# A change to a kernel

A Trainium2 kernel in raw Bass. Each change is traced through the code before it is run; then its result is given, and at the end why.

## The inputs

The reference program's inputs, by name, type and shape:

~~~text
x: float32 [16, 256, 256]
itok_B_0_6: int32 [16]
L0_cond_down_w: float32 [8, 256, 128]
L0_cond_down_b: float32 [8, 128]
L0_cond_up_w: float32 [8, 128, 256]
L0_cond_up_b: float32 [8, 256]
L0_cond_ln_g: float32 [8, 256]
L0_cond_ln_b: float32 [8, 256]
L0_ffn_gate_w: float32 [256, 8]
L0_ffn_gate_b: float32 [8]
L0_ffn_sh_w1: float32 [256, 1024]
L0_ffn_sh_b1: float32 [1024]
L0_ffn_sh_w2: float32 [1024, 256]
L0_ffn_sh_b2: float32 [256]
L0_ffn_ew1: float32 [8, 256, 1024]
L0_ffn_eb1: float32 [8, 1024]
L0_ffn_ew2: float32 [8, 1024, 256]
L0_ffn_eb2: float32 [8, 256]
~~~

## The kernel

This version passes the check below. Parts that the changes do not touch are left out, as marked.

~~~python
import itertools
from contextlib import ExitStack
import concourse.bass as bass
from concourse import mybir
F32 = mybir.dt.float32
F16 = mybir.dt.float16
I32 = mybir.dt.int32
U32 = mybir.dt.uint32
ALU = mybir.AluOpType
ACT = mybir.ActivationFunctionType
AX = mybir.AxisListType
B, S, D = 16, 256, 256
NE, I = 8, 1024
P = 128
NP = B // 2
TS = 256
NF = 2 * B * S // TS
NX = NF - 1 + NE
CAP = B * S + TS
ROWS = NE * CAP + TS
RH = 2 * D + 8
EXPMASK = 0x7F800000
TINY = 1e-30
NOWHERE = 1 << 20
NM = NE + 4
FIRST = -7
NS = 4 * NP
def base(p):
    return 7 * p // 2 + FIRST
def at(s, o):
    return [p for p in range(NP) if s - base(p) == o]
UNITS = [(NE, 0), (NE, 1)] + [(e, m) for e in range(NE) for m in range(2)]
NU = len(UNITS)
EARLY = 4
START = [-6, -2, 24, 27]
PACE = 8
def early(s, d):
    return [u for u in range(EARLY) if s == START[u] + d]
def late(n, c, d):
    return [u for u in range(EARLY, NU) if 4 * n + c - PACE * (u - EARLY) == d]
def adaln_moe(nc, x, xt, ids, wpack, vecs, gnb, gate_w, gate_b, w1, w2, b1, b2, out):
    ctx = ExitStack()
    with ctx:
        def sb(name, shape, dt):
            return ctx.enter_context(nc.sbuf_tensor(name, shape, dt))
        def sem(name):
            return ctx.enter_context(nc.semaphore(name))
        xs_d = nc.dram_tensor("xs_rows", (ROWS, RH // 2), I32, kind="Internal").ap()
        wreg = sb("wreg", [P, NE * 4096], F32)
        hf = sb("hf", [P, 4, 512], F32)
        hh = sb("hh", [P, 2, 4096], F16)
        hl = sb("hl", [P, 2, 4096], F16)
        stage = sb("stage", [P, 2, 2048], F32)
        xT16 = sb("xT16", [P, 3, 2048], F16)
        b2w = sb("b2w", [P, 2, 2, D], F32)
        b2t = sb("b2t", [P, 3, D], F32)
        b2s = sb("b2s", [P, D], F32)
        prm = sb("prm", [P, NE + 1, 16], F32)
        prme = sb("prme", [P, 3, 16], F32)
        ident = sb("ident", [P, P], F32)
        b1t = sb("b1t", [P, NE + 1, 8], F32)
        mxa = sb("mxa", [P, NM], F32)
        sm = sb("sm", [P, 20], F32)
        xgm = sb("xgm", [P, 6, 2, 4], F32)
        wsel = sb("wsel", [P, 4, 3, 2], F32)
        etab = sb("etab", [1, 4 * NX + NE], I32)
        we = wreg[:, :].bitcast(F16)
        weu = we.rearrange("p (e m h n) -> p e m h n", e=NE, m=2, h=2)
        wsh = weu[:, NE - 1, :, :, :]
        def carve(first, end, *sizes):
            ends = list(itertools.accumulate(sizes, initial=first))
            assert ends[-1] <= end, (ends[-1], end)
            return [wreg[:, a:a + n] for a, n in zip(ends, sizes)]
        SLOT = [4096 * i for i in range(NE + 1)]
        xT_, wpk_, zT_, st_, mv_, rs_, gnb_t, gw_, gwh_, gb, mxs, mxd, onesf, idt_, ones_, tri_, half = carve(
            SLOT[2], SLOT[3], 1536, 1540, 512, 24, 16, 48, 32, 16, 16, NE, NM, NM, P, B, 64, 64, 4)
        ups_, gbs_, Mp_, r_iota, base_, Lg_, MX_, EX_, ix_, MQ_, PQ_, pos_, rw_, mgs = carve(
            SLOT[3], SLOT[4], 768, 2048, 64, NE, 16, 64, 64, 64, 64, 128, 64, 24, 32, 4)
        yb_, k_iota, e_iota, j_iota, ltri_, t0_, t3_, zpad_, ge_ = carve(
            SLOT[4], 19408, 2048, NX, NE, 16, 64, 5 * NE, 2 * NX, RH, 128)
        xr_, acc_ = carve(19408, SLOT[7], 3120, 6144)
        tg_, = carve(SLOT[3] + 3500, SLOT[4], NX * NE)
        xT = xT_.rearrange("p (s n) -> p s n", s=3)
        wpk = wpk_[:, 0:1539].rearrange("p (s n) -> p s n", s=3)
        zT = zT_.rearrange("p (s n) -> p s n", s=2)
        st = st_.rearrange("p (i a) -> p i a", a=6)
        mv = mv_.rearrange("p (r i a) -> p r i a", r=2, a=2)
        rs = rs_.rearrange("p (r k i) -> p r k i", r=2, k=6)
        gw = gw_.rearrange("p (k e) -> p k e", k=2)
        gwh = gwh_.bitcast(F16).rearrange("p (k n) -> p k n", k=2)
        idt = idt_[0:1, :].bitcast(I32)
        ups = ups_.rearrange("p (s d) -> p s d", s=3)
        gbs = gbs_.rearrange("p (s q d) -> p s q d", s=4, q=2)
        yb = yb_.rearrange("p (r b n) -> p r b n", r=2, b=2)
        ones, tri = ones_.bitcast(F16), tri_.bitcast(F16)
        Mp = Mp_.bitcast(F16).rearrange("p (r k e) -> p r k e", r=2, e=NE)
        base16 = base_.bitcast(F16)[0:1, 0:32].rearrange("p (i e) -> p i e", e=NE)
        Lg, MX, EX = (a.rearrange("p (r i e) -> p r i e", r=2, e=NE) for a in (Lg_, MX_, EX_))
        ix8 = ix_.bitcast(U32).rearrange("p (r i e) -> p r i e", r=2, e=NE)
        MQ = MQ_.rearrange("p (r i q e) -> p r i q e", r=2, q=2, e=NE)
        PQ = PQ_.rearrange("p (i q e) -> p i q e", q=2, e=NE)
        pos = pos_.bitcast(I32).rearrange("p (r i q) -> p r i q", r=3, q=2)
        rw = rw_.rearrange("p (k i) -> p k i", i=4)
        xr = xr_.bitcast(F16).rearrange("p (r i n) -> p r i n", r=3, n=RH)
        acc = acc_.rearrange("p (r i d) -> p r i d", r=6, d=D)
        zpad = zpad_.bitcast(F16).rearrange("p (j n) -> p j n", j=2)
        ltri = ltri_[0:1, :].rearrange("p (a b) -> p a b", b=NE)
        t0 = t0_[0:1, :].rearrange("p (k e) -> p k e", e=NE)
        t3 = t3_[0:1, :].rearrange("p (k n) -> p k n", n=NX)
        ge = ge_[0:1, :].rearrange("p (a b) -> p a b", b=16)
        tg = tg_[0:1, :].rearrange("p (a b) -> p a b", b=NE)
        H = [ctx.enter_context(nc.psum_tensor(f"H{i}", [P, 512], F32)) for i in range(4)]
        Y = [ctx.enter_context(nc.psum_tensor(f"Y{i}", [P, 512], F32)) for i in range(2)]
        U = ctx.enter_context(nc.psum_tensor("U", [P, 512], F32))
        Z = ctx.enter_context(nc.psum_tensor("Z", [P, 512], F32))
        XS, XI, XM = sm[:, 0:1], sm[:, 1:2], sm[:, 2:3]
        HI_, TMP, WI, HB = sm[:, 3:4], sm[:, 4:5], sm[:, 5:6], sm[:, 6:7]
        XN, GM, TMP2 = sm[:, 7:8], sm[:, 8:9], sm[:, 9:10]
        small_max = sm[0:NM, 10:11]
        GS, GI, LS = sm[:, 11:12], sm[:, 14:15], sm[:, 15:16]
        M = H[3]
        LG = M[:, 0:64].rearrange("p (i n) -> p i n", i=4)
        RANK = M[:, 64:96].rearrange("p (i e) -> p i e", e=NE)
        COUNT = M[:, 96:104]
        def bound(u):
            return (M if u < 2 else U)[:, 0:P]
        def part(u):
            return sm[:, 16 + u % 2:17 + u % 2]
        def scale_of(u):
            return sm[:, 12 + u % 2:13 + u % 2]
        def unit_dst(u):
            ex, m = UNITS[u]
            return wsh[:, m, :, :] if ex == NE else weu[:, ex, m, :, :]
        def xT16_of(p):
            return xT16[:, p % 3, :].rearrange("p (a t) -> p a t", a=4)
        def xTe_of(n):
            return xT16[:, (0, 0, 2)[n % 3], (n % 3 == 1) * 1024:(n % 3 == 1) * 1024 + 1024].rearrange("p (a t) -> p a t", a=4)
        b2f = xT16[:, 1, 0:1024].bitcast(F32).rearrange("p (j d) -> p j d", j=2)
        hhw = hh[:, 1, 2048:3072].bitcast(F32).rearrange("p (j d) -> p j d", j=2)
        hlw = hl[:, 1, 2048:3072].bitcast(F32).rearrange("p (j d) -> p j d", j=2)
        def yo_of(n):
            return (hhw, hlw)[n % 2]
        def acc_of(b):
            return acc[:, b // 2 % 6, 2 * (b % 2):2 * (b % 2) + 2, :]
        def yb_of(b):
            return yb[:, b // 2 % 2, b % 2, :]
        def bc(ap, shape):
            return ap.broadcast_to(shape)
        d_small, d_ids, d_sc, d_add, d_pad = (sem("d_" + n) for n in ("small", "ids", "sc", "add", "pad"))
        d_b2s = sem("d_b2s")
        d_x = [sem(f"d_x{i}") for i in range(12)]
        d_xT, d_wp, d_up = ([sem(f"d_{n}{i}") for i in range(3)] for n in ("xT", "wp", "up"))
        d_gb = [sem(f"d_gb{i}") for i in range(4)]
        d_tr = [sem(f"d_tr{i}") for i in range(3)]
        d_row = [sem(f"d_row{i}") for i in range(3)]
        d_out = [sem(f"d_out{i}") for i in range(6)]
        d_st = [sem(f"d_st{i}") for i in range(2)]
        d_xe, d_b2 = ([sem(f"d_{n}{i}") for i in range(3)] for n in ("xe", "b2"))
        d_me = [sem(f"d_me{i}") for i in range(6)]
        p_mxr, p_mxb, p_sum, p_cnt = (sem("p_" + n) for n in ("mxr", "mxb", "sum", "cnt"))
        p_z, p_up, p_lg, p_rank, p_h, p_y = (sem("p_" + n) for n in ("z", "up", "lg", "rank", "h", "y"))
        pe_h, pe_y = sem("pe_h"), sem("pe_y")
        a_z, a_n, a_xh, a_ex, a_g, a_hh, a_sum, a_high = (sem("a_" + n) for n in ("z", "n", "xh", "ex", "g", "hh", "sum", "high"))
        ae_g, ae_prm, ae_b2 = sem("ae_g"), sem("ae_prm"), sem("ae_b2")
        v_own = sem("v_own")
        v_mxs, v_mxd, v_xs, v_gate, v_const, v_zpad = (sem("v_" + n) for n in ("mxs", "mxd", "xs", "gate", "const", "zpad"))
        v_y, v_rs, v_t, v_xl, v_L, v_M, v_sc, v_pos, v_meta = (sem("v_" + n) for n in ("y", "rs", "t", "xl", "L", "M", "sc", "pos", "meta"))
        v_lo, v_acc, v_scale, v_low, v_ptab, v_etab = (sem("v_" + n) for n in ("lo", "acc", "scale", "low", "ptab", "etab"))
        ve_lo, v_yo, v_sel = (sem("v_" + n) for n in ("elo", "yo", "sel"))
        q_set, q_ident, q_tri, q_iota = (sem("q_" + n) for n in ("set", "ident", "tri", "iota"))
        q_xb, q_xn, q_acc, q_tok, q_b2 = (sem("q_" + n) for n in ("xb", "xn", "acc", "tok", "b2"))
        q_root, v_var = sem("q_root"), sem("v_var")
        out_rows = out.rearrange("b s d -> (b s) d")
        def scattered(eng):
            for i in range(3):
                eng.wait_ge(d_row[i], 16 * 8 * len(range(i, NP, 3)))
        def stored(eng):
            for i in range(6):
                eng.wait_ge(d_out[i], 32 * len(range(i, NP, 6)))
        def stage_source(u):
            ex, m = UNITS[u]
            dst = stage[:, u % 2, :]
            if m == 0:
                return w1[ex].rearrange("(k p) n -> p k n", p=P), dst.rearrange("p (k n) -> p k n", k=2)
            return w2[ex].rearrange("(k p) n -> p k n", p=P), dst.rearrange("p (k n) -> p k n", k=8)
        def sync_program(sp):
            def load_x(b):
                if b >= 12:
                    sp.wait_ge(d_out[b // 2 % 6], 32)
                sp.dma_start(acc_of(b), x[b].rearrange("(j p) d -> p j d", p=P)).then_inc(d_x[b % 12], 16)
            def load_xT(b):
                if b >= 3:
                    sp.wait_ge(p_z, b - 2)
                sp.dma_start(xT[:, b % 3, :], xt[b].rearrange("p k n -> p (k n)")).then_inc(d_xT[b % 3], 16)
            def load_adapter(b):
                if b >= 3:
                    sp.wait_ge(p_up, b - 2)
                    sp.wait_ge(q_xb, b - 2)
                r = sp.value_load(idt[0:1, b:b + 1], min_val=0, max_val=NE - 1)
                sp.dma_start(wpk[:, b % 3, :], wpack[bass.ds(r, 1), :, :].rearrange("a p n -> p (a n)")).then_inc(d_wp[b % 3], 16)
                sp.dma_start(ups[:, b % 3, :], vecs[bass.ds(r, 1), 0:D].broadcast_to([P, D])).then_inc(d_up[b % 3], 16)
            def load_gb(b):
                if b >= 4:
                    sp.wait_ge(q_xn, b - 3)
                r = sp.value_load(idt[0:1, b:b + 1], min_val=0, max_val=NE - 1)
                sp.dma_start(gbs[:, b % 4, :, :].rearrange("p q d -> p (q d)"), vecs[bass.ds(r, 1), D:3 * D].broadcast_to([P, 2 * D])).then_inc(d_gb[b % 4], 16)
            def turn_rows(p):
                sp.wait_ge(v_xl, p + 1)
                if p >= 3:
                    sp.wait_ge(p_h, 8 * (p - 2))
                    sp.wait_ge(p_lg, p - 2)
                for i in range(4):
                    sp.dma_start_transpose(xT16_of(p)[:, :, i * P:(i + 1) * P], xr[:, p % 3, i, 0:2 * D]).then_inc(d_tr[p % 3], 16)
            def load_stage(u):
                if u >= 2:
                    sp.wait_ge(v_low, u - 1)
                src, dst = stage_source(u)
                sp.dma_start(dst, src).then_inc(d_st[u % 2], 16)
            def store_out(b):
                sp.wait_ge(v_acc, b + 1)
                sp.dma_start(out[b].rearrange("(j p) d -> p j d", p=P), acc_of(b)).then_inc(d_out[b // 2 % 6], 16)
            def pad(e):
                r = sp.value_load(etab[0:1, 4 * NX + e:4 * NX + e + 1], min_val=0, max_val=ROWS - TS)
                sp.dma_start(xs_d[bass.ds(r, TS), :].rearrange("(j p) n -> p j n", p=P), zpad[:, :, :].bitcast(I32)).then_inc(d_pad, 16)
            def load_rows(n):
                if n == 0:
                    scattered(sp)
                    sp.wait_ge(d_pad, 16 * (NE + 1))
                if n < 3:
                    sp.wait_ge(p_h, 8 * (NP - 1))
                    sp.wait_ge(p_lg, NP - 1)
                else:
                    sp.wait_ge(pe_h, 4 * (n - 2))
                r = sp.value_load(etab[0:1, NX + n:NX + n + 1], min_val=0, max_val=ROWS - TS)
                sp.dma_start_transpose(xTe_of(n), xs_d[bass.ds(r, TS), 0:D].bitcast(F16)).then_inc(d_xe[n % 3], 16)
                if n >= 6:
                    sp.wait_ge(d_add, 32 * (n - 5))
                sp.dma_start(xgm[:, n % 6, :, :], xs_d[bass.ds(r, TS), D:RH // 2].bitcast(F32).rearrange("(j p) d -> p j d", p=P)).then_inc(d_me[n % 6], 16)
                if n >= 3:
                    sp.wait_ge(q_b2, 3 * (n - 2))
                e = sp.value_load(etab[0:1, n:n + 1], min_val=0, max_val=NE - 1)
                sp.dma_start(b2t[:, n % 3, :], b2[bass.ds(e, 1), :].broadcast_to([P, D])).then_inc(d_b2[n % 3], 16)
            sp.dma_start(idt[:, :], ids.rearrange("(a b) -> a b", a=1)).then_inc(d_ids, 16)
            load_xT(0)
            sp.wait_ge(d_ids, 16)
            load_adapter(0)
            load_x(0)
            load_xT(1)
            load_adapter(1)
            load_x(1)
            load_gb(0)
            load_gb(1)
            load_xT(2)
            load_adapter(2)
            load_x(2)
            load_x(3)
            for s in range(FIRST, NS):
                for p in at(s, -2):
                    if p >= 2:
                        load_x(2 * p)
                        load_x(2 * p + 1)
                    for b in range(max(3, 2 * p), 2 * p + 2):
                        load_xT(b)
                        load_adapter(b)
                for p in at(s, -1):
                    if p:
                        load_gb(2 * p)
                        load_gb(2 * p + 1)
                for p in at(s, 6):
                    turn_rows(p)
                if s >= 6 and s % 2 == 0:
                    store_out((s - 6) // 2)
                for u in range(2, EARLY):
                    if s == START[u] - 1:
                        load_stage(u)
                if s == 0:
                    sp.wait_ge(v_zpad, 1)
                    sp.dma_start(xs_d[NE * CAP:ROWS, :].rearrange("(j p) n -> p j n", p=P), zpad[:, :, :].bitcast(I32)).then_inc(d_pad, 16)
                    sp.dma_start(b2s[:, :], b2[NE:NE + 1, :].broadcast_to([P, D])).then_inc(d_b2s, 16)
                if s == 26:
                    sp.wait_ge(v_ptab, 1)
                    for e in range(NE):
                        pad(e)
                if s == 27:
                    sp.wait_ge(v_etab, 1)
                if s == 30:
                    for n in range(2):
                        load_rows(n)
            load_stage(EARLY)
            for b in range(B - 3, B):
                store_out(b)
            for n in range(NX + 1):
                if n + 2 < NX:
                    load_rows(n + 2)
                for c in range(4):
                    for u in late(n, c, -8):
                        load_stage(u)
            sp.wait_ge(d_add, 32 * NX)
        def gpsimd_program(pool):
            pool.memset(ident[:, :], 0.0).then_inc(q_set, 1)
            pool.memset(ones[:, :], 1.0).then_inc(q_set, 1)
            pool.memset(onesf[:, :], 1.0).then_inc(q_set, 1)
            pool.memset(half[:, :], -0.5).then_inc(q_set, 1)
            pool.wait_ge(q_set, 4)
            pool.affine_select(out=ident[:, :], in_=ident[:, :], compare_op=ALU.not_equal, fill=1.0, base=0,
                               pattern=[[-1, P]], channel_multiplier=1).then_inc(q_ident, 1)
            pool.affine_select(out=tri[:, :], in_=ones[:, :], compare_op=ALU.is_gt, fill=0.0, base=0,
                               pattern=[[1, P]], channel_multiplier=-1).then_inc(q_tri, 1)
            pool.iota(t3_[:, 0:NX].bitcast(I32), pattern=[[1, NX]], base=0, channel_multiplier=0).then_inc(q_iota, 1)
            def xb(b):
                pool.wait_ge(d_up[b % 3], 16 * (b // 3 + 1))
                pool.wait_ge(d_x[b % 12], 16 * (b // 12 + 1))
                if b >= 4:
                    pool.wait_ge(v_xl, b // 2 - 1)
                    pool.wait_ge(q_acc, b - 3)
                    pool.wait_ge(a_xh, b // 2 - 1)
                pool.tensor_tensor(yb_of(b).rearrange("p (j d) -> p j d", j=2), acc_of(b),
                                   bc(ups[:, b % 3, :].unsqueeze(1), [P, 2, D]), ALU.add).then_inc(q_xb, 1)
            def root(p):
                pool.wait_ge(v_var, p + 1)
                pool.tensor_tensor(rs[:, p % 2, 1, :], rs[:, p % 2, 0, :], half[:, :], ALU.pow).then_inc(q_root, 1)
            def rows(b):
                pool.wait_ge(v_t, b + 1)
                y = yb_of(b).rearrange("p (j d) -> p j d", j=2)
                pool.tensor_tensor(y, y, bc(gbs[:, b % 4, 1:2, :], [P, 2, D]), ALU.add).then_inc(q_xn, 1)
            def residual(b):
                pool.wait_ge(q_xn, b + 1)
                pool.tensor_tensor(acc_of(b), acc_of(b), yb_of(b).rearrange("p (j d) -> p j d", j=2), ALU.add).then_inc(q_acc, 1)
            def tokens(p):
                if p >= 3:
                    pool.wait_ge(d_row[p % 3], 16 * 8 * (p // 3))
                pool.iota(xr[:, p % 3, :, 2 * D + 6:RH].bitcast(I32), pattern=[[P, 4], [0, 1]], base=512 * p, channel_multiplier=1).then_inc(q_tok, 1)
            def scatter(p, i):
                pool.wait_ge(v_pos, p + 1)
                pool.wait_ge(v_meta, p + 1)
                pool.wait_ge(v_xl, p + 1)
                pool.wait_ge(q_tok, p + 1)
                for q in range(2):
                    pool.indirect_dma_start(xs_d, bass.IndirectOffsetOnAxis(pos[:, p % 3, i, q:q + 1], 0), xr[:, p % 3, i, :].bitcast(I32), None).then_inc(d_row[p % 3], 16)
            for s in range(FIRST, NS):
                for p in at(s, 11):
                    scatter(p, 2)
                    scatter(p, 3)
                for p in at(s, 3):
                    root(p)
                for p in at(s, 5):
                    rows(2 * p)
                    rows(2 * p + 1)
                for p in at(s, 0):
                    xb(2 * p)
                for p in at(s, 1):
                    xb(2 * p + 1)
                for p in at(s, 6):
                    residual(2 * p)
                    residual(2 * p + 1)
                    tokens(p)
                for p in at(s, 10):
                    scatter(p, 0)
                    scatter(p, 1)
            def weigh_bias(n):
                pool.wait_ge(v_sel, n + 1)
                pool.wait_ge(d_b2[n % 3], 16 * (n // 3 + 1))
                if n >= 2:
                    pool.wait_ge(v_yo, n - 1)
                for j in range(2):
                    pool.tensor_scalar(b2w[:, n % 2, j, :], b2t[:, n % 3, :], wsel[:, n % 4, 0, j:j + 1], None, ALU.mult).then_inc(q_b2, 1)
                pool.wait_ge(q_b2, 3 * n + 2)
                pool.wait_ge(ae_b2, 2 * n + 2)
                pool.tensor_tensor(b2w[:, n % 2, :, :], b2w[:, n % 2, :, :], b2f[:, :, :], ALU.add).then_inc(q_b2, 1)
            def add_rows(n):
                pool.wait_ge(v_yo, n + 1)
                if n:
                    pool.wait_ge(d_add, 32 * n)
                for j in range(2):
                    pool.indirect_dma_start(out_rows, bass.IndirectOffsetOnAxis(xgm[:, n % 6, j, 3:4].bitcast(I32), 0), yo_of(n)[:, j, :],
                                            None, bounds_check=B * S - 1, oob_is_err=False, compute_op=ALU.add).then_inc(d_add, 16)
            weigh_bias(0)
            stored(pool)
            for n in range(1, NX):
                weigh_bias(n)
                add_rows(n - 1)
            add_rows(NX - 1)
        def scalar_program(act):
            def load_shared(m):
                src, dst = stage_source(m)
                act.dma_start(dst, src).then_inc(d_st[m], 16)
            for dst, src in ((gnb_t[:, :], gnb.rearrange("t e (a c) -> (t e a) c", c=32)),
                             (b1t[:, :, :], b1),
                             (gw[:, :, :], gate_w.rearrange("(k p) e -> p k e", p=P)),
                             (gb[:, :], gate_b.rearrange("(a e) -> a e", a=1).broadcast_to([P, NE]))):
                act.dma_start(dst, src, allow_slow_non_contiguous=True).then_inc(d_small, 16)
            load_shared(0)
            def relu(b):
                act.wait_ge(p_z, b + 1)
                if b >= 2:
                    act.wait_ge(p_up, b - 1)
                act.activation(zT[:, b % 2, :], Z[:, 0:256], ACT.Relu, bias=wpk[:, b % 3, 512:513]).then_inc(a_z, 1)
            def norm(p):
                act.wait_ge(v_rs, p + 1)
                r = rs[:, p % 2, :, :]
                for i in range(4):
                    y = yb[:, p % 2, i // 2, i % 2 * D:(i % 2 + 1) * D]
                    act.activation(y, y, ACT.Identity, bias=r[:, 5, i:i + 1], scale=r[:, 4, i:i + 1]).then_inc(a_n, 1)
            def high_rows(p):
                act.wait_ge(q_xn, 2 * p + 2)
                act.wait_ge(v_xs, 1)
                if p >= 3:
                    act.wait_ge(d_row[p % 3], 16 * 8 * (p // 3))
                    act.wait_ge(d_tr[p % 3], 16 * 4 * (p // 3))
                act.activation(xr[:, p % 3, :, 0:D], yb[:, p % 2, :, :].rearrange("p b (j d) -> p (b j) d", j=2), ACT.Copy, scale=XS).then_inc(a_xh, 1)
            def exps(p):
                act.wait_ge(v_sc, p + 1)
                act.activation(EX[:, p % 2, :, :], EX[:, p % 2, :, :], ACT.Exp).then_inc(a_ex, 1)
            def unit_out_free(u):
                ex, m = UNITS[u]
                if m == 0 and ex == 2:
                    act.wait_ge(v_xl, NP)
                    act.wait_ge(q_acc, B)
                    act.wait_ge(p_up, B)
                    act.wait_ge(v_etab, 1)
                    act.wait_ge(d_pad, 16 * (NE + 1))
                    scattered(act)
                if m == 0 and ex == 4:
                    stored(act)
                if m == 0 and ex == NE - 1:
                    act.wait_ge(p_y, B)
            def unit_sums(u):
                unit_out_free(u)
                act.wait_ge(d_st[u % 2], 16 * (u // 2 + 1))
                if u >= 2:
                    act.wait_ge(p_sum, u - 1)
                act.activation(unit_dst(u)[:, 0, :], stage[:, u % 2, :], ACT.Abs, accum_out=part(u)).then_inc(a_sum, 1)
            def unit_high(u):
                act.wait_ge(a_sum, u + 1)
                act.wait_ge(v_scale, u + 1)
                act.activation(unit_dst(u)[:, 0, :], stage[:, u % 2, :], ACT.Copy, scale=scale_of(u)).then_inc(a_high, 1)
            def gelu(t, c):
                g = 8 * t + c
                pr = prm[:, NE, :]
                act.wait_ge(p_h, g + 1)
                act.wait_ge(v_scale, 1)
                if g >= 4:
                    act.wait_ge(v_lo, (g - 4) // 2 + 1)
                act.activation(hf[:, g % 4, :], H[g % 3][:, :], ACT.Gelu_apprx_tanh, bias=pr[:, c:c + 1], scale=pr[:, 8:9]).then_inc(a_g, 1)
            def high_h(t, q):
                pr = prm[:, NE, :]
                g = 8 * t + 2 * q
                act.wait_ge(a_g, g + 2)
                if t >= 2:
                    act.wait_ge(p_y, 2 * (t - 1))
                act.activation(hh[:, t % 2, q * 1024:(q + 1) * 1024], hf[:, g % 4:g % 4 + 2, :].rearrange("p a n -> p (a n)"), ACT.Copy, scale=pr[:, 9:10]).then_inc(a_hh, 1)
            for s in range(FIRST, NS):
                t, q = s // 4, s % 4
                if s >= 0:
                    gelu(t, 2 * q)
                    gelu(t, 2 * q + 1)
                    high_h(t, q)
                for p in at(s, 0):
                    relu(2 * p)
                for p in at(s, 1):
# ... lines 461 to 490 left out
            def first_bias(n):
                act.wait_ge(v_sel, n + 1)
                if n:
                    act.wait_ge(q_b2, 3 * n)
                else:
                    act.wait_ge(d_b2s, 16)
                for j in range(2):
                    act.activation(b2f[:, j, :], b2s[:, :], ACT.Copy, scale=wsel[:, n % 4, 2, j:j + 1]).then_inc(ae_b2, 1)
# ... lines 499 to 508 left out
        def vector_program(dve):
            own = itertools.count(1)
            def pow2(src, inverse, scale, tmp=TMP):
                dve.tensor_scalar(tmp.bitcast(I32), src.bitcast(I32), EXPMASK, None, ALU.bitwise_and).then_inc(v_own, 1)
                dve.wait_ge(v_own, next(own))
                dve.tensor_scalar(inverse, tmp, TINY, 2.0 ** -14, ALU.max, ALU.mult).then_inc(v_own, 1)
                dve.wait_ge(v_own, next(own))
                return dve.reciprocal(scale, inverse)
# ... lines 517 to 550 left out
            def gate_halves():
                pow2(mxa[:, NE + 3:NE + 4], GI, GS, TMP2).then_inc(v_own, 1)
                dve.wait_ge(v_own, next(own))
                dve.tensor_scalar(LS, GI, XI, None, ALU.mult).then_inc(v_own, 1)
                next(own)
                dve.tensor_scalar(gwh[:, :, 0:NE], gw[:, :, :], GS, None, ALU.mult).then_inc(v_own, 1)
                dve.wait_ge(v_own, next(own))
                dve.scalar_tensor_tensor(gwh[:, :, NE:2 * NE], gw[:, :, :], GS, gwh[:, :, 0:NE], ALU.mult, ALU.subtract).then_inc(v_gate, 1)
            def constants():
                dve.tensor_scalar(base16[:, :, :], bc(k_iota[0:1, 0:NE].unsqueeze(1), [1, 4, NE]), float(CAP), None, ALU.mult).then_inc(v_own, 1)
                next(own)
                dve.tensor_scalar(e_iota[0:1, :], k_iota[0:1, 0:NE], float(CAP), None, ALU.mult).then_inc(v_own, 1)
                next(own)
                dve.tensor_scalar(j_iota[0:1, :], k_iota[0:1, 0:16], float(TS), None, ALU.mult).then_inc(v_own, 1)
                dve.wait_ge(v_own, next(own))
                dve.tensor_tensor(ltri, bc(k_iota[0:1, 0:NE].unsqueeze(2), [1, NE, NE]), bc(k_iota[0:1, 0:NE].unsqueeze(1), [1, NE, NE]),
                                  ALU.is_ge).then_inc(v_const, 1)
# ... lines 568 to 584 left out
            def unit_low(u):
                dve.wait_ge(a_high, u + 1)
                dve.scalar_tensor_tensor(unit_dst(u)[:, 1, :], stage[:, u % 2, :], scale_of(u), unit_dst(u)[:, 0, :],
                                         ALU.mult, ALU.subtract).then_inc(v_low, 1)
# ... lines 589 to 602 left out
            def variances(p, n):
                dve.wait_ge(v_own, n)
                dve.tensor_scalar(rs[:, p % 2, 0, :], mv[:, p % 2, :, 1], 1e-5, None, ALU.add).then_inc(v_var, 1)
            def roots(p):
                m, r = mv[:, p % 2, :, :], rs[:, p % 2, :, :]
                dve.wait_ge(q_root, p + 1)
                dve.scalar_tensor_tensor(r[:, 2, :], r[:, 1, :], -0.5, r[:, 0, :], ALU.mult, ALU.mult).then_inc(v_own, 1)
                dve.wait_ge(v_own, next(own))
                dve.tensor_tensor(r[:, 3, :], r[:, 2, :], r[:, 1, :], ALU.mult).then_inc(v_own, 1)
                dve.wait_ge(v_own, next(own))
                dve.scalar_tensor_tensor(r[:, 4, :], r[:, 3, :], 1.5, r[:, 1, :], ALU.add, ALU.mult).then_inc(v_own, 1)
                dve.wait_ge(v_own, next(own))
                dve.scalar_tensor_tensor(r[:, 5, :], m[:, :, 0], -1.0, r[:, 4, :], ALU.mult, ALU.mult).then_inc(v_rs, 1)
            def gain(b):
                dve.wait_ge(a_n, 2 * b + 2)
                dve.wait_ge(d_gb[b % 4], 16 * (b // 4 + 1))
                y = yb_of(b).rearrange("p (j d) -> p j d", j=2)
                dve.tensor_tensor(y, y, bc(gbs[:, b % 4, 0:1, :], [P, 2, D]), ALU.mult).then_inc(v_t, 1)
            def low_rows(p):
                dve.wait_ge(a_xh, p + 1)
                dve.scalar_tensor_tensor(xr[:, p % 3, :, D:2 * D], yb[:, p % 2, :, :].rearrange("p b (j d) -> p (b j) d", j=2), XS,
                                         xr[:, p % 3, :, 0:D], ALU.mult, ALU.subtract).then_inc(v_xl, 1)
            def choose(p):
                r = p % 2
                L = Lg[:, r, :, :]
# ... lines 628 to 652 left out
            def place(p):
                r = p % 2
                dve.wait_ge(p_rank, p + 1)
                dve.tensor_tensor(PQ, MQ[:, r, :, :, :], bc(RANK.unsqueeze(2), [P, 4, 2, NE]), ALU.mult).then_inc(v_own, 1)
                dve.wait_ge(v_own, next(own))
                if p >= 3:
                    dve.wait_ge(d_row[p % 3], 16 * 8 * (p // 3))
                with nc.allow_low_precision("positions"):
                    dve.reduce_sum(pos[:, p % 3, :, :], PQ, AX.X).then_inc(v_pos, 1)
# ... lines 662 to 721 left out
            def low_h(t, q):
                pr = prm[:, NE, :]
                g = 8 * t + 2 * q
                dve.wait_ge(a_hh, 4 * t + q + 1)
                if t >= 2:
                    dve.wait_ge(p_y, 2 * (t - 1))
                dve.scalar_tensor_tensor(hl[:, t % 2, q * 1024:(q + 1) * 1024], hf[:, g % 4:g % 4 + 2, :].rearrange("p a n -> p (a n)"), pr[:, 9:10],
                                         hh[:, t % 2, q * 1024:(q + 1) * 1024], ALU.mult, ALU.subtract).then_inc(v_lo, 1)
            def shared_rows(b):
                pr = prm[:, NE, :]
                dve.wait_ge(p_y, b + 1)
                dve.wait_ge(q_acc, b + 1)
                a = acc_of(b).rearrange("p j d -> p (j d)")
                dve.scalar_tensor_tensor(a, Y[b % 2][:, :], pr[:, 10:11], a, ALU.mult, ALU.add).then_inc(v_acc, 1)
# ... lines 736 to 740 left out
                    low_rows(p)
                for p in at(s, 4):
                    roots(p)
                for p in at(s, 5):
                    gain(2 * p)
                    gain(2 * p + 1)
                for p in at(s, 10):
                    place(p)
                    weigh(p)
                for p in at(s, 8):
                    choose(p)
                for p in at(s, 2):
                    statistics(2 * p)
                for p in at(s, 3):
                    variances(p, statistics(2 * p + 1))
                if s == 28:
                    tables()
                if s == -1:
                    gate_halves()
                    constants()
                for u in early(s, 4 if s < 4 else 3):
                    unit_low(u)
                for u in early(s, 2):
                    unit_scale(u)
                if s >= 0:
                    low_h(t, q)
            def split_h(n, c):
                pr = prme[:, n % 3, :]
                dst = slice(c * 512, (c + 1) * 512)
                if n >= 2:
                    dve.wait_ge(pe_y, n - 1)
                else:
                    dve.wait_ge(p_y, B - 2 + 2 * n)
                dve.wait_ge(ae_g, 8 * n + 2 * c + 2)
                dve.tensor_scalar(hh[:, n % 2, dst], hf[:, c, :], pr[:, 9:10], None, ALU.mult).then_inc(v_own, 1)
                dve.wait_ge(v_own, next(own))
                dve.scalar_tensor_tensor(hl[:, n % 2, dst], hf[:, c, :], pr[:, 9:10], hh[:, n % 2, dst],
                                         ALU.mult, ALU.subtract).then_inc(ve_lo, 1)
            def select(n):
                pr, w, m = prme[:, n % 3, :], wsel[:, n % 4, :, :], xgm[:, n % 6, :, :]
                dve.wait_ge(d_me[n % 6], 16 * (n // 6 + 1))
                dve.wait_ge(ae_prm, n + 1)
                if n >= 4:
                    dve.wait_ge(q_b2, 3 * (n - 3))
                    dve.wait_ge(v_yo, n - 3)
                dve.tensor_scalar(w[:, 2, :], m[:, :, 2], pr[:, 11:12], None, ALU.is_equal).then_inc(v_own, 1)
                next(own)
                dve.scalar_tensor_tensor(w[:, 0, :], m[:, :, 2], pr[:, 11:12], m[:, :, 0], ALU.is_equal, ALU.mult).then_inc(v_own, 1)
                dve.wait_ge(v_own, next(own))
                dve.tensor_tensor(w[:, 0, :], w[:, 0, :], m[:, :, 1], ALU.add).then_inc(v_sel, 1)
                dve.wait_ge(v_sel, n + 1)
                dve.tensor_scalar(w[:, 1, :], w[:, 0, :], pr[:, 10:11], None, ALU.mult).then_inc(v_own, 1)
                dve.wait_ge(v_own, next(own))
            def evacuate(n):
                dve.wait_ge(pe_y, n + 1)
                dve.wait_ge(q_b2, 3 * n + 3)
                if n >= 2:
                    dve.wait_ge(d_add, 32 * (n - 1))
                for j in range(2):
                    t = dve.scalar_tensor_tensor(yo_of(n)[:, j, :], Y[n % 2][:, j * D:(j + 1) * D], wsel[:, n % 4, 1, j:j + 1],
                                                 b2w[:, n % 2, j, :], ALU.mult, ALU.add)
                t.then_inc(v_yo, 1)
            for n in range(NX + 1):
                if n < NX:
                    for c in range(4):
                        split_h(n, c)
                        for u in late(n, c, 6):
                            unit_low(u)
                        for u in late(n, c, 4):
                            unit_scale(u)
                        if n == 0 and c == 0:
                            shared_rows(B - 3)
                        if n == 0 and c == 3:
                            shared_rows(B - 2)
                            shared_rows(B - 1)
                    select(n)
                if n >= 1:
                    evacuate(n - 1)
        def tensor_program(pe):
            pe.wait_ge(v_mxs, 1)
            pe.wait_ge(q_ident, 1)
            pe.matmul(U[0:NM, 0:P], mxs[:, :], ident[:, :], start=True, stop=True).then_inc(p_mxr, 1)
            pe.wait_ge(v_mxd, 1)
            pe.wait_ge(q_set, 4)
            pe.matmul(U[:, 128:128 + NM], onesf[0:NM, :], mxd[0:NM, :], start=True, stop=True).then_inc(p_mxb, 1)
            def unit_bound(u):
                pe.wait_ge(a_sum, u + 1)
                if u:
                    pe.wait_ge(v_scale, u)
                if u == 2:
                    pe.wait_ge(v_y, B)
                pe.matmul(bound(u), part(u).broadcast_to([P, P]), ident[:, :], start=True, stop=True).then_inc(p_sum, 1)
            def down(b):
                pe.wait_ge(d_wp[b % 3], 16 * (b // 3 + 1))
                pe.wait_ge(d_xT[b % 3], 16 * (b // 3 + 1))
                if b:
                    pe.wait_ge(a_z, b)
                for k in range(2):
                    t = pe.matmul(Z[:, 0:256], wpk[:, b % 3, k * P:(k + 1) * P], xT[:, b % 3, k * 256:(k + 1) * 256],
                                  start=k == 0, stop=k == 1)
                t.then_inc(p_z, 1)
            def up(b):
                pe.wait_ge(a_z, b + 1)
                if b:
                    pe.wait_ge(v_y, b)
                else:
                    pe.wait_ge(v_xs, 1)
                for j in range(2):
                    t = pe.matmul(U[:, j * D:(j + 1) * D], zT[:, b % 2, j * P:(j + 1) * P], wpk[:, b % 3, 256:512], start=True, stop=True)
                t.then_inc(p_up, 1)
            def logits(p):
                pe.wait_ge(d_tr[p % 3], 16 * 4 * (p // 3 + 1))
                pe.wait_ge(v_gate, 1)
                if p:
                    pe.wait_ge(v_pos, p)
                else:
                    pe.wait_ge(v_scale, 2)
                xp = xT16_of(p)
                for i in range(4):
                    for k in range(2):
                        pe.matmul(LG[:, i, :], xp[:, k, i * P:(i + 1) * P], gwh[:, k, 0:2 * NE], start=k == 0, stop=False, skip_group_check=True)
                    for k in range(2):
                        t = pe.matmul(LG[:, i, 0:NE], xp[:, 2 + k, i * P:(i + 1) * P], gwh[:, k, 0:NE], start=False, stop=k == 1, skip_group_check=True)
                t.then_inc(p_lg, 1)
            def rank(p):
                r = p % 2
                pe.wait_ge(v_M, p + 1)
                pe.wait_ge(v_const, 1)
                pe.wait_ge(v_L, p + 1)
                if p == 0:
                    pe.wait_ge(q_tri, 1)
                pe.matmul(RANK, ones[0:1, :], base16, start=True, stop=False)
                pe.matmul(RANK, tri[:, :], Mp[:, r, 3:7, :], start=False, stop=False)
                for k in range(3):
                    pe.matmul(RANK, ones[:, :], Mp[:, r, k:k + 4, :], start=False, stop=False)
                t = pe.matmul(RANK, ones[:, :], bc(Mp[:, r, 7:8, :], [P, 4, NE]), start=False, stop=True)
                t.then_inc(p_rank, 1)
            def total():
                pe.wait_ge(v_pos, NP)
                pe.matmul(COUNT, ones[:, :], Mp[:, NP % 2, 7, :], start=True, stop=True).then_inc(p_cnt, 1)
            def gemm1(t, c):
                g = 8 * t + c
                if c == 0:
                    pe.wait_ge(d_tr[t % 3], 16 * 4 * (t // 3 + 1))
                    if t == 0:
                        pe.wait_ge(v_low, 1)
                if g >= 3:
                    pe.wait_ge(a_g, g - 2)
                xp = xT16_of(t)
                for n, (k, h, a) in enumerate((k, h, a) for k in range(2) for h, a in ((0, 0), (0, 2), (1, 0))):
                    m = pe.matmul(H[g % 3][:, :], wsh[:, 0, h, k * 1024 + c * P:k * 1024 + c * P + P], xp[:, a + k, :], start=n == 0, stop=n == 5)
                m.then_inc(p_h, 1)
            def gemm2(t, j):
                pe.wait_ge(v_lo, 4 * t + 4)
                b = 2 * t + j // 2
                if j % 2 == 0 and b >= 2:
                    pe.wait_ge(v_acc, b - 1)
                if t == 0 and j == 0:
                    pe.wait_ge(v_low, 2)
                for c in range(8):
                    for n, (hx, h) in enumerate(((hh, 0), (hh, 1), (hl, 0))):
                        m = pe.matmul(Y[b % 2][:, j % 2 * D:(j % 2 + 1) * D], hx[:, t % 2, c * 512 + j * P:c * 512 + (j + 1) * P],
                                      wsh[:, 1, h, c * D:(c + 1) * D], start=c == 0 and n == 0, stop=c == 7 and n == 2)
                if j % 2:
                    m.then_inc(p_y, 1)
            for s in range(FIRST, NS):
                t, q = s // 4, s % 4
                if s >= 0:
                    gemm1(t, 2 * q)
                    gemm1(t, 2 * q + 1)
                for p in at(s, 9):
                    rank(p)
                for p in at(s, 7):
                    logits(p)
                for p in at(s, 1):
                    up(2 * p)
                    down(2 * p + 1)
                for p in at(s, 2):
                    up(2 * p + 1)
                for p in at(s, 0):
                    down(2 * p)
                for u in early(s, 1 if s < 4 else 2):
                    unit_bound(u)
                if s == 28:
                    total()
                if s >= 4:
                    gemm2(t - 1, q)
            def expert_gemm1(n, e):
                pe.wait_ge(d_xe[n % 3], 16 * (n // 3 + 1))
                xp = xTe_of(n)
                for c in range(4):
                    if n:
                        pe.wait_ge(ae_g, 8 * (n - 1) + 2 * c + 2)
                    else:
                        pe.wait_ge(a_g, 8 * NP)
                    for half in range(2):
                        col = (2 * c + half) * P
                        for i, (k, h, a) in enumerate((k, h, a) for k in range(2) for h, a in ((0, 0), (0, 2), (1, 0))):
                            m = pe.matmul(H[c][:, half * 256:(half + 1) * 256], we[:, bass.ds(e + h * 2048 + k * 1024 + col, P)],
                                          xp[:, a + k, :], start=i == 0, stop=i == 5)
                    m.then_inc(pe_h, 1)
                    for u in late(n, c, 3):
                        unit_bound(u)
            def expert_gemm2(n, e):
                pe.wait_ge(ve_lo, 4 * n + 4)
                if n >= 2:
                    pe.wait_ge(v_yo, n - 1)
                else:
                    pe.wait_ge(v_acc, B - 1 + n)
                for j in range(2):
                    for c in range(8):
                        for i, (hx, h) in enumerate(((hh, 0), (hh, 1), (hl, 0))):
                            m = pe.matmul(Y[n % 2][:, j * D:(j + 1) * D], hx[:, n % 2, c * 256 + j * P:c * 256 + (j + 1) * P],
                                          we[:, bass.ds(e + 4096 + h * 2048 + c * D, D)], start=c == 0 and i == 0, stop=c == 7 and i == 2)
                m.then_inc(pe_y, 1)
            pe.wait_ge(v_etab, 1)
            slot = None
            for n in range(NX + 1):
                before = slot
                if n < NX:
                    ready = pe.value_load(etab[0:1, 3 * NX + n:3 * NX + n + 1], min_val=4, max_val=2 * NE + 2)
                    slot = pe.value_load(etab[0:1, 2 * NX + n:2 * NX + n + 1], min_val=0, max_val=8192 * (NE - 1))
                    pe.wait_ge(v_low, ready)
                    expert_gemm1(n, slot)
                if n == 0:
                    for j in range(4):
                        gemm2(NP - 1, j)
                else:
                    expert_gemm2(n - 1, before)
        block = ctx.enter_context(nc.Block())
        block.sync(sync_program)
        block.gpsimd(gpsimd_program)
        block.scalar(scalar_program)
        block.vector(vector_program)
        block.tensor(tensor_program)
def kernel(**inputs):
    import numpy as np
    import concourse.bacc as bacc
    from concourse.bass_utils import run_bass_kernel_spmd
    g = {k: np.ascontiguousarray(v) for k, v in inputs.items()}
    wd, wu = g["L0_cond_down_w"], g["L0_cond_up_w"]
    lay = {
        "x": g["x"],
        "xt": g["x"].reshape(B, S, 2, P).transpose(0, 3, 2, 1),
        "ids": g["itok_B_0_6"],
        "wpack": np.concatenate([wd[:, 0:P, :], wd[:, P:2 * P, :], wu, g["L0_cond_down_b"][:, :, None]], axis=2),
        "vecs": np.concatenate([g["L0_cond_up_b"], g["L0_cond_ln_g"], g["L0_cond_ln_b"]], axis=1),
        "gnb": np.stack([g["L0_cond_ln_g"], g["L0_cond_ln_b"]]),
        "gate_w": g["L0_ffn_gate_w"],
        "gate_b": g["L0_ffn_gate_b"],
        "w1": np.concatenate([g["L0_ffn_ew1"], g["L0_ffn_sh_w1"][None]]),
        "w2": np.concatenate([g["L0_ffn_ew2"], g["L0_ffn_sh_w2"][None]]),
        "b1": np.concatenate([g["L0_ffn_eb1"], g["L0_ffn_sh_b1"][None]]).reshape(NE + 1, I // P, P).transpose(2, 0, 1),
        "b2": np.concatenate([g["L0_ffn_eb2"], g["L0_ffn_sh_b2"][None]]),
    }
    nc = bacc.Bacc("TRN2", target_bir_lowering=False, num_devices=1)
    arrays, args = {}, []
    for name, a in lay.items():
        arrays[f"in_{name}"] = np.ascontiguousarray(a)
        args.append(nc.dram_tensor(f"in_{name}", a.shape, mybir.dt.from_np(a.dtype), kind="ExternalInput").ap())
    args.append(nc.dram_tensor("out_y", (B, S, D), F32, kind="ExternalOutput").ap())
    adaln_moe(nc, *args)
    r = run_bass_kernel_spmd(nc, [arrays], core_ids=[0])
    return r.results[0]["out_y"]
~~~

## The check

Each version is built for the chip and then run in the instruction-level simulator with its race detector on. The run must end, and the outputs must be finite and agree with the reference within bounds. A version can fail by a data race, a semaphore race, a deadlock, NaN or inf, wrong values, a read of memory that it has not written, or a refusal by the build. The simulator fills memory that was never written with NaN and refuses most reads of bytes that still belong to an earlier tile. The race detector takes semaphore waits and drains, with what follows from them, as order. Queue order serves between TensorE's matmuls and transposes, except in the row-tile case below; on another engine it does not order a compute instruction's write after an earlier compute instruction's read, whatever the distance. It also counts as data races, when nothing orders them, two engines on one PSUM bank and 32-partition quadrant, reads included; two matmuls from different row tiles of one tiling mode into one bank and quadrant; and two Pool instructions in which different Q7 cores both read or both write the same 16 partitions, the cores being counted from each operand's start partition. A wait on an engine's compute instruction covers its earlier compute instructions. Most reads of SBUF or PSUM bytes last written under another tensor's name are refused, padding included.

## Change 1, to the kernel above

~~~diff
--- before.py
+++ after.py
@@ -33,7 +33,7 @@
 NU = len(UNITS)
 EARLY = 4
 START = [-6, -2, 24, 27]
-PACE = 8
+PACE = 6
 def early(s, d):
     return [u for u in range(EARLY) if s == START[u] + d]
 def late(n, c, d):
@@ -908,6 +908,8 @@
                 if s >= 0:
                     gemm1(t, 2 * q)
                     gemm1(t, 2 * q + 1)
+                if s >= 4:
+                    gemm2(t - 1, q)
                 for p in at(s, 9):
                     rank(p)
                 for p in at(s, 7):
@@ -923,8 +925,6 @@
                     unit_bound(u)
                 if s == 28:
                     total()
-                if s >= 4:
-                    gemm2(t - 1, q)
             def expert_gemm1(n, e):
                 pe.wait_ge(d_xe[n % 3], 16 * (n // 3 + 1))
                 xp = xTe_of(n)
~~~

### Trace

1. The hunks, in order.
- Hunk 1: `PACE = 8` becomes `PACE = 6`. It feeds `late(n, c, d)`, which schedules units 4 to 17: `load_stage` on sync (d = -8), `unit_bound` on TensorE (d = 3), `unit_scale` (d = 4) and `unit_low` (d = 6) on VectorE, and ScalarE's unit work. Buffers: `stage`, `wreg`, `sm`, `prm`, bank U. Semaphores: `d_st`, `a_sum`, `p_sum`, `v_scale`, `a_high`, `v_low`.
- Hunks 2 and 3: in the TensorE loop over s, `gemm2(t - 1, q)` moves from the end of the step to just after the two `gemm1` calls. Banks Y0 and Y1; waits `v_lo`, `v_acc`, `v_low`; increment `p_y`.

2. Range of `late` at the end. NF = 2*16*256/256 = 32 and NX = 32 - 1 + 8 = 39. NU = 2 + 16 = 18. The test is `4 * n + c - PACE * (u - EARLY) == d`. For u = 17 the latest use, d = 6, falls at 6*13 + 6 = 84, so n = 21, c = 0. That is below 39. Each late unit comes sooner than before, so `pe.wait_ge(v_low, ready)` gains margin at the far end.

3. Range of `late` at the start, consumer sides. For u = 4 the steps at d = 3, 4, 6 are 3, 4, 6. For u = 5 they are 9, 10, 12. All are non-negative, so `unit_bound(5)` sits at n = 2, c = 1, `unit_scale(5)` at n = 2, c = 2, and `unit_low(5)` at n = 3, c = 0.

4. Range of `late` at the start, loads. Is every unit loaded exactly once? The code is `for u in late(n, c, -8): load_stage(u)`, with n from 0 to 39 and c from 0 to 3.
- u = 4: step -8, never reached, but `load_stage(EARLY)` issues it explicitly.
- u = 5: step 6 - 8 = -2, never reached. With the old pace it was 8 - 8 = 0, that is n = 0, c = 0.
- u = 6: step 4, n = 1, c = 0.
- u = 7: step 10, n = 2, c = 2.
- u = 17: step 70, n = 17, c = 2.
Could another line load unit 5? The loop over s uses `for u in range(2, EARLY)`, so units 2 and 3 only. `load_shared(m)` on ScalarE is printed for m = 0, and its call for m = 1 lies in omitted lines. No printed line issues `load_stage(5)`.

5. Value of `d_st[1]`. Odd units use this semaphore, 16 each. Unit 1 gives 16 and unit 3 gives 32. `unit_sums(5)` waits `d_st[u % 2]` at 16 * (5 // 2 + 1) = 48. The only remaining increments come from units 7, 9 and later. `load_stage(7)` first does `sp.wait_ge(v_low, u - 1)`, that is `v_low` at 6.

6. Can `v_low` reach 6? The sixth increment is `unit_low(5)`, which waits `a_high` at 6. `unit_high(5)` waits `a_sum` at 6, produced by `unit_sums(5)`, which waits on `d_st[1]` at 48. The cycle is: sync at unit 7 waits on VectorE, VectorE on ScalarE, and ScalarE on a load that comes only from sync after its wait. `load_stage(6)` waits `v_low` at 5 and passes, but it increments `d_st[0]`, so it does not help.

7. TensorE in that cycle. `unit_bound(5)` at n = 2, c = 1 does `pe.wait_ge(a_sum, u + 1)`, that is 6, and blocks. If tile 1 or 2 already needed expert 1, `ready` = 6 would block it earlier. `tables` is left out, but either path ends stopped. The late part of `scalar_program` is also omitted; whatever its order, ScalarE must process unit 5 for `a_sum` to count past 5, and `unit_sums` is printed.

8. The moved `gemm2`. At s = 4, `gemm2(0, 0)` waits `v_lo` at 4. `low_h(0, 3)` is at VectorE step 3, and nothing there needs TensorE's step 4. At s = 26, t = 6, q = 2, `gemm2(5, 2)` waits `v_lo` at 24, given at step 23, and `v_acc` at 10. VectorE's step 26 waits `p_sum` at 3 from `unit_bound(2)`, now behind `gemm2(5, 2)`. The `v_lo` part does not depend on step 26. `shared_rows` for b = 9 has an omitted call site; `store_out((s - 6) // 2)` reaches b = 9 at s = 24, which agrees with an earlier step.

9. Races from the move. `gemm2` writes Y only, while `rank`, `logits` and `unit_bound` write H3 or U. `p_y` still sits on the last matmul of each b, and each reader keeps its own wait. No new pair of engines meets on a bank.

10. Weighing. The move shows no fault in the printed lines. The pace change drops the load of unit 5 on every schedule, because its step is -2. The stall comes around tiles 1 to 3 of the expert phase, before unit 5's staged data is read, so no stale `stage` read precedes it: the wait at 48 holds. The forecast is a hang, with sync, ScalarE, VectorE and TensorE all stopped around unit 5.

Verdict before the run: it deadlocks (chance of passing: 2 in 100).

### Result

The version deadlocked.

~~~text
DeadlockException: Deadlock detected!
simulate(): machine quiescent with 7 timeline(s) still parked — deadlock:
  Core 0: SP waits for PL, PL waits for DVE, DVE waits for ACT, ACT waits for SP.
  Core 0: SP is stuck at I-1084 (TensorLoad, kernel.py:241): q_b2 (Sem213) is 3 and must be >= 6. PL I-2935 (TensorScalarPtr, kernel.py:366) would add 1, but comes 1 instruction after I-2934, where PL is stuck; 113 more instructions would add to it.
  Core 0: PL is stuck at I-2934 (EventSemaphore, just before kernel.py:366): v_sel (Sem204) is 1 and must be >= 2. DVE I-6628 (TensorTensor, kernel.py:790) would add 1, but comes 5 instructions after I-6620, where DVE is stuck; 37 more instructions would add to it.
  Core 0: DVE is stuck at I-6620 (TensorScalarPtr, kernel.py:775): ae_g (Sem177) is 14 and must be >= 16. ACT I-4130 (Activation, kernel.py:489) would add 1, but comes 3 instructions after I-4126, where ACT is stuck; 297 more instructions would add to it.
  Core 0: ACT is stuck at I-4126 (EventSemaphore, just before kernel.py:432): d_st1 (Sem144) is 32 and must be >= 48. SP I-1098 (DMACopy, kernel.py:218) would add 16, but comes 5 instructions after I-1084, where SP is stuck; 5 more instructions would add to it.
  Core 0: PE is stuck at I-10653 (EventSemaphore, just before kernel.py:832): a_sum (Sem175) is 5 and must be >= 6. ACT I-4127 (Activation, kernel.py:432) would add 1, but comes 1 instruction after I-4126, where ACT is stuck; 12 more instructions would add to it.
~~~

## Trying a fix

Steps 4 to 6 found it: `d_st1` at 32, needing 48, is the missing `load_stage(5)`. SP's I-1098 is unit 7's load, behind I-1084's `q_b2` wait. The repair must issue unit 5 after unit 4, before those waits; consumer offsets are sound.

~~~diff
--- before.py
+++ after.py
@@ -288,4 +288,5 @@
                         load_rows(n)
             load_stage(EARLY)
+            load_stage(EARLY + 1)
             for b in range(B - 3, B):
                 store_out(b)
~~~

Unit 5 now supplies the missing 16. Its wait, `v_low` at 4, needs `unit_low(3)` at VectorE's step 30, which requires no later store or row load, so the added SP wait should close no cycle. It also protects the reused `stage` half. From unit 6 on, each load is issued once. The remaining risk is the omitted ScalarE schedule at the shorter pace, or a race from the moved `gemm2`; the semaphore chains make both unlikely. Chance of passing: 91 in 100.

The patched version passed the check.

The run confirms the missing load as the cause, and the patch cures it; the patched version was not run on a chip. The patch keeps the whole change. SP's added wait for `unit_low(3)` puts no new order on the last three stores: `store_out(B - 3)` waits for `shared_rows(B - 3)`, which VectorE runs after `unit_low(3)`. After `load_rows(2)` in the first expert pass is another place, not run. "consumer offsets are sound" could be read only for printed consumers: ScalarE's late offsets are left out, and only the pass bears them out. That `unit_low(3)` needs no later store or row load rests on left-out lines too, among them ScalarE's call for unit 3. The moved `gemm2` was not tested alone.

## Why change 1 failed

The deciding rule comes from the code: every awaited load needs an issuer, and a step-selected call whose step falls before the loop is silently skipped. Before the change, unit 5's load fell exactly on the loop's first step. A chip would hang too, since the only loads left that could raise that count come after sync's stop and wait on `v_low` for unit 5 to be finished; not run.

The trace in hindsight. The forecast was right; step 4 with step 5 decided it.

Step 2 is false in "Each late unit comes sooner than before": unit 4 keeps its steps, as `PACE` multiplies 0. Step 6 is false in "sync at unit 7 waits on VectorE": sync stops earlier, in `load_rows(4)`, on `q_b2`, through Pool. Step 7 is false in "TensorE in that cycle": the reported cycle closes without PE, which only waits on ScalarE's `a_sum`. Step 10 leaves Pool out of the stopped engines.

ScalarE's late order rested on left-out lines. The result shows that its unit 5 wait comes before the activation that would next raise `ae_g`. It also settles that PE stops in `unit_bound(5)`. The moved `gemm2` stands in the patched version, which passed.

To carry over. When the pace of a schedule selected by `step == offset` changes, list for each unit the step of every call selected so, negative offsets included, and check that a call whose step falls outside the loop, before its start or past its end, is issued elsewhere.
